# A change to a kernel

A Trainium2 kernel in raw Bass. Each change is traced through the code before it is run; then its result is given, and at the end why.

## The inputs

The reference program's inputs, by name, type and shape:

~~~text
L0_attn_x: float32 [4, 1024, 128]
L0_attn_qkv_w: float32 [128, 16, 192]
L0_attn_qkv_b: float32 [16, 192]
L0_attn_out_w: float32 [16, 64, 128]
L0_attn_out_b: float32 [128]
L0_ffn_w_gate: int32 [384, 128]
L0_ffn_w_up: int32 [384, 128]
L0_ffn_w_down: int32 [128, 384]
L1_attn_ln_w: float32 [128]
L1_attn_ln_b: float32 [128]
L1_attn_w_slow: float32 [128, 3088]
L1_attn_w_out: float32 [1024, 128]
L1_ffn_Wg: float32 [128, 8]
L1_ffn_W1: float32 [8, 128, 256]
L1_ffn_b1: float32 [8, 256]
L1_ffn_W2: float32 [8, 256, 128]
L1_ffn_b2: float32 [8, 128]
~~~

## The kernel

This version passes the check below. Parts that the changes do not touch are left out, as marked.

~~~python
from contextlib import ExitStack
import concourse.bass as bass
from concourse import mybir
F32 = mybir.dt.float32
F32R = mybir.dt.float32r
BF16 = mybir.dt.bfloat16
I32 = mybir.dt.int32
ALU = mybir.AluOpType
ACT = mybir.ActivationFunctionType
AX = mybir.AxisListType
P = 128
E = 128
B, S = 4, 1024
ROWS = S // P
H, D = 16, 64
PAIRS = H // 2
HID = 384
NHID = HID // P
X, XH, NXB = 8, 256, 2
TOP = 2
QG = 2
GB = ROWS // QG
EPS = 1e-5
SCALE = D ** -0.5
INT_SCALE = 1.0 / 127.0
MASKED = -0.7 * 3.4028234663852886e38
COLUMNS = 2 * H + X * NXB + 2
CREDIT = 1
SCORES = 2 * ROWS
FLIPS = GB + 2 * GB
def flips_before(qb):
    return qb if qb < GB else GB + 2 * (qb - GB)
def block_kernel(nc, x, qkv_w, qkv_b, out_w, out_b, w_gate, w_up, w_down, ln_w, ln_b, w_slow, w_out,
                 Wg, W1, b1, W2, b2, out):
    top = ExitStack()
    with top:
        def sem(name):
            return top.enter_context(nc.semaphore(name))
        def sbuf(name, shape, dt=F32, where=top):
            return where.enter_context(nc.sbuf_tensor(name, shape, dt))
        def psum(name, shape, dt=F32):
            return top.enter_context(nc.psum_tensor(name, shape, dt))
# ... lines 43 to 62 left out
def layer0(nc, sem, sbuf, kept, x, qkv_w, qkv_b, out_w, out_b, w_gate, w_up, w_down, ln_w, ln_b, w_slow, w_out, Wg, b1, b2, late):
# ... lines 64 to 67 left out
    with ctx:
        def sb(name, shape, dt=F32):
            return sbuf(name, shape, dt, ctx)
        ident_bf = sb("ident_bf", [P, P], BF16)
        mask = sb("mask", [P, P], BF16)
# ... lines 73 to 130 left out
        def group(qb):
            return qb // GB, (GB if qb < GB else 0)
        def columns_of(qb):
            half = 512 * (qb % 2) if qb < GB else 0
            return slice(half, half + P * (qb + 1))
        with nc.Block() as block:
            @block.sync
            def _(sp):
# ... lines 139 to 147 left out
                sp.dma_start(stage[2 * H:2 * H + X * NXB, :], b1.rearrange("x (j p) -> (x j) p", p=P)).then_inc(stage_loaded, 16)
                sp.dma_start(stage[COLUMNS - 2:COLUMNS - 1, :], ln_w.unsqueeze(0)).then_inc(stage_loaded, 16)
                sp.dma_start(stage[COLUMNS - 1:COLUMNS, :], ln_b.unsqueeze(0)).then_inc(stage_loaded, 16)
                sp.dma_start(outb_bc[:], out_b.unsqueeze(0).broadcast_to([P, E])).then_inc(small_loaded, 16)
                sp.dma_start(bv_bc[:].rearrange("p (h d) -> p h d", h=H),
                             qkv_b[:, 2 * D:3 * D].unsqueeze(0).broadcast_to([P, H, D])).then_inc(small_loaded, 16)
                with sp.Fori(0, B) as b:
                    with sp.Fori(0, PAIRS) as n:
# ... lines 156 to 161 left out
            def _(pool):
# ... lines 163 to 181 left out
                for c in range(3):
                    pool.dma_start(slow_sb[:, c, :].rearrange("p (h d) -> p h d", h=H),
                                   slow_v[:, :, c * D:(c + 1) * D]).then_inc(late_loaded, 16)
                pool.dma_start(beta_w[:].unsqueeze(2), slow_v[:, :, 3 * D:3 * D + 1],
                               allow_slow_non_contiguous=True).then_inc(late_loaded, 16)
                pool.dma_start(wout_sb[:], w_out.rearrange("(n p) e -> p n e", p=P)).then_inc(late_loaded, 16)
                pool.dma_start(wg_sb[:], Wg).then_inc(late_loaded, 16)
                pool.dma_start(b2_sb[:], b2).then_inc(late_loaded, 16)
                with pool.Fori(0, B) as b:
# ... lines 191 to 193 left out
                    pool.tensor_tensor(xn[:], xn_all[:, bass.ds(b, 1), :, :].rearrange("p a r e -> p (a r) e"),
                                       zero[:].unsqueeze(1).broadcast_to([P, ROWS, E]), ALU.add).then_inc(xn_placed, 1)
                    pool.wait_ge(small_loaded, 32)
                    pool.tensor_tensor(x1[:, bass.ds(b, 1), :, :].rearrange("p a r e -> p (a r) e"),
                                       x1[:, bass.ds(b, 1), :, :].rearrange("p a r e -> p (a r) e"),
                                       outb_bc[:].unsqueeze(1).broadcast_to([P, ROWS, E]), ALU.add).then_inc(xob_ready, 1)
                    with pool.Fori(0, PAIRS) as n:
                        pool.wait_ge(pair_loaded, 80 * (b * PAIRS + n + 1))
# ... lines 202 to 205 left out
            def _(act):
# ... lines 207 to 209 left out
                def keep_part(it, n, h, c):
                    act.wait_ge(proj_made, 4 * it + 2 * c + h + 1)
                    act.wait_ge(bq_scaled, 1)
                    bias = (bq8, bk)[c]
                    act.activation((q_st, k_hi)[c][h][:], pair[h][:], ACT.Identity, bias=bias[:, bass.ds(2 * n + h, 1)]
                                   ).then_inc(hi_kept, 1)
                def softmax(it, qb, h):
                    i = 2 * qb + h
                    act.wait_ge(max_ready, it * SCORES + i + 1)
                    act.activation(probs[:, h, qb % 2, 0:P * (qb + 1)], pair[h][:, columns_of(qb)], ACT.Exp,
                                   bias=neg_max[:, i:i + 1], accum_out=row_sum[:, i:i + 1]).then_inc(probs_ready, 1)
                def keep_flip(it, qb, h):
                    g, key0 = group(qb)
                    lo = 0 if g == 0 else GB
                    act.wait_ge(flipped1, it * FLIPS + flips_before(qb) + (h if g else 0) + 1)
                    at = P * (qb % GB)
                    act.activation(probs_T[:, h, key0 + lo:key0 + qb + 1, at:at + P],
                                   flip[1][:, 0:P * (qb + 1 - lo)].rearrange("p (k q) -> p k q", q=P),
                                   ACT.Copy).then_inc(flip1_kept, 1)
                def keep_recip(it, g):
                    act.wait_ge(recip_flipped, it * QG + g + 1 + CREDIT)
                    act.wait_ge(att_kept, it * QG + g + CREDIT)
                    act.activation(recip_T[:], misc[:], ACT.Copy).then_inc(recipT_kept, 1)
                def begin(it):
                    for qb in range(2):
                        for h in range(2):
                            softmax(it, qb, h)
# ... lines 237 to 264 left out
                with act.Fori(0, B) as b:
# ... lines 266 to 275 left out
                    with act.Fori(0, PAIRS - 1) as n:
                        unit(b * PAIRS + n, n, True)
                    unit(b * PAIRS + PAIRS - 1, PAIRS - 1, False)
            @block.vector
            def _(dve):
# ... lines 281 to 286 left out
                with dve.Fori(0, B) as b:
# ... lines 288 to 298 left out
                    for r in range(ROWS):
                        last = dve.tensor_scalar(xn_all[:, bass.ds(b, 1), r, :].rearrange("p a e -> p (a e)"), rows[r],
                                                 mv[:, r, 0:1], rstd[:, r:r + 1], ALU.subtract, ALU.mult)
                    last.then_inc(xn_ready, 1)
                dve.wait_ge(ints_loaded, 48)
# ... lines 304 to 313 left out
                def keep_rest(it, n, h, c):
                    dve.wait_ge(hi_kept, 4 * it + 2 * c + h + 1)
                    rows = slice(D, P) if c == 0 else slice(0, P)
                    bias = (bq8, bk)[c]
                    dve.scalar_tensor_tensor((q_st, k_lo)[c][h][rows, :], pair[h][rows, :], bias[rows, bass.ds(2 * n + h, 1)],
                                             (q_st, k_hi)[c][h][rows, :].bitcast(F32), ALU.add, ALU.subtract
                                             ).then_inc(lo_kept, 1)
                def maximum(it, qb, h):
                    i = 2 * qb + h
                    dve.wait_ge(scores_ready, it * SCORES + i + 1)
                    dve.tensor_reduce(out=neg_max[:, i:i + 1], in_=pair[h][:, columns_of(qb)], axis=AX.X,
                                      op=ALU.max, negate=True).then_inc(max_ready, 1)
                def keep_flip(it, qb, h):
                    g, key0 = group(qb)
                    hi = qb + 1 if g == 0 else GB
                    dve.wait_ge(flipped0, it * FLIPS + flips_before(qb) + (h if g else 0) + 1)
                    at = P * (qb % GB)
                    dve.tensor_copy(probs_T[:, h, key0:key0 + hi, at:at + P],
                                    flip[0][:, 0:P * hi].rearrange("p (k q) -> p k q", q=P)).then_inc(flip0_kept, 1)
                def invert(it, g):
                    dve.wait_ge(probs_ready, it * SCORES + 2 * GB * (g + 1) + CREDIT)
                    dve.wait_ge(recip_flipped, it * QG + g + CREDIT)
                    dve.reciprocal(recip[:], row_sum[:, 2 * GB * g:2 * GB * (g + 1)]).then_inc(recip_step, 1)
                    dve.wait_ge(recip_step, it * QG + g + 1)
                    dve.tensor_copy(recip_x[:], recip[:].unsqueeze(2).broadcast_to([P, 2 * GB, D])).then_inc(recip_ready, 1)
                def normalise(it, n, g):
                    dve.wait_ge(recipT_kept, it * QG + g + 1 + CREDIT)
                    dve.wait_ge(pv_ready, it * QG + g + 1)
                    dve.tensor_tensor(att_T[:, bass.ds(n, 1), 512 * g:512 * (g + 1)].rearrange("p a q -> p (a q)"),
                                      accum[:], recip_T[:], ALU.mult).then_inc(att_kept, 1)
                def begin(it, n):
                    for qb in range(2):
                        for h in range(2):
                            maximum(it, qb, h)
                    dve.wait_ge(v_made, it + 1 + CREDIT)
                    for f in range(2):
                        dve.tensor_tensor(v_sb[:, GB * f:GB * (f + 1), :], flip[f][:].rearrange("p (r d) -> p r d", r=GB),
                                          bv_bc[:, bass.ds(n * 2 * D, 2 * D)].unsqueeze(1).broadcast_to([P, GB, 2 * D]),
                                          ALU.add).then_inc(v_kept, 1)
                def unit(it, n, more):
# ... lines 354 to 360 left out
                    maximum(it, 4, 1)
                    invert(it, 0)
                    maximum(it, 5, 0)
                    normalise(it, n, 0)
# ... lines 365 to 371 left out
                    for h in range(2):
                        if more:
                            keep_rest(it + 1, n + 1, h, 0)
                        keep_flip(it, ROWS - 1, h)
                    invert(it, 1)
                    if more:
                        for h in range(2):
# ... lines 379 to 382 left out
                with dve.Fori(0, B) as b:
# ... lines 384 to 393 left out
                    with dve.Fori(0, PAIRS - 1) as n:
                        unit(b * PAIRS + n, n, True)
                    unit(b * PAIRS + PAIRS - 1, PAIRS - 1, False)
                    dve.wait_ge(xob_ready, b + 1)
                    for f in range(2):
# ... lines 399 to 402 left out
            def _(pe):
# ... lines 404 to 417 left out
                def project(it, h, c):
                    if c:
                        pe.wait_ge(lo_kept, 4 * it + h + 1)
                    for half in range(2):
                        last = pe.matmul(pair[h][:, 512 * half:512 * (half + 1)],
                                         lhsT=w_qk[:, c, h, :, :].rearrange("p c d -> p (c d)"),
                                         rhs=xnT[:, 512 * half:512 * (half + 1)], start=True, stop=True)
                    last.then_inc(proj_made, 1)
                def project_values(it):
                    for r in range(ROWS):
                        last = pe.matmul(flip[r // GB][:, P * (r % GB):P * (r % GB + 1)], lhsT=xnT[:, P * r:P * (r + 1)],
                                         rhs=w_v[:].rearrange("p h d -> p (h d)"), start=True, stop=True)
                    last.then_inc(v_made, 1)
                def score(it, qb, h):
                    if qb < 2:
                        pe.wait_ge(lo_kept, 4 * it + 2 + h + 1)
                    elif qb < GB:
                        pe.wait_ge(probs_ready, it * SCORES + 2 * (qb - 2) + h + 1 + CREDIT)
                    else:
                        pe.wait_ge(probs_ready, it * SCORES + 2 * (qb - 1) + h + 1 + CREDIT)
                    L = P * (qb + 1)
                    at = columns_of(qb).start
                    for lo in range(0, L, 512):
                        w = max(2 * P, min(512, L - lo))
                        for k, part in enumerate((k_hi, k_lo)):
                            pe.matmul(pair[h][:, at + lo:at + lo + w], lhsT=q_st[h][:, P * qb:P * (qb + 1)],
                                      rhs=part[h][:, lo:lo + w], start=k == 0, stop=k == 1 and lo + 512 < L)
                    pe.matmul(pair[h][:, at + L - P:at + L], lhsT=ident_bf[:], rhs=mask[:], start=False, stop=True
                              ).then_inc(scores_ready, 1)
                def flip_probs(it, qb, h):
                    pe.wait_ge(probs_ready, it * SCORES + 2 * qb + h + 1 + CREDIT)
                    at0 = it * FLIPS + flips_before(qb) + CREDIT
                    todo = [(h, at0, 0, qb + 1)] if qb < GB else [(0, at0 + h, 0, GB), (1, at0 + h, GB, qb + 1)]
                    for f, before, lo, hi in todo:
                        pe.wait_ge((flip0_kept, flip1_kept)[f], before)
                        for k in range(lo, hi):
                            last = pe.transpose(flip[f][:, P * (k - lo):P * (k - lo + 1)],
                                                probs[:, h, qb % 2, P * k:P * (k + 1)], ident[:])
                        last.then_inc((flipped0, flipped1)[f], 1)
                def flip_recip(it, g):
                    pe.wait_ge(recip_ready, it * QG + g + 1)
                    pe.wait_ge(recipT_kept, it * QG + g + CREDIT)
                    for qb in range(GB):
                        last = pe.transpose(misc[:, P * qb:P * (qb + 1)],
                                            recip_x[:, 2 * qb:2 * qb + 2, :].rearrange("p h d -> p (h d)"), ident[:])
                    last.then_inc(recip_flipped, 1)
                def weigh(it, g):
                    done = it * FLIPS + flips_before(GB * (g + 1)) + CREDIT
                    pe.wait_ge(flip0_kept, done)
                    pe.wait_ge(flip1_kept, done)
                    pe.wait_ge(att_kept, it * QG + g + CREDIT)
                    keys, key0 = GB * (g + 1), group(g * GB)[1]
                    for k in range(keys):
                        at = P * max(0, k - GB * g)
                        for h in range(2):
                            last = pe.matmul(accum[D * h:D * (h + 1), at:512], lhsT=v_sb[:, k, D * h:D * (h + 1)],
                                             rhs=probs_T[:, h, key0 + k, at:512], start=k == 0, stop=k == keys - 1)
                    last.then_inc(pv_ready, 1)
                def begin(it):
                    for qb in range(2):
                        for h in range(2):
                            score(it, qb, h)
                    project_values(it)
# ... lines 481 to 517 left out
                with pe.Fori(0, B) as b:
# ... lines 519 to 531 left out
                    for j in range(NHID):
                        for h, w_T in enumerate((gate_T, up_T)):
                            if j == 0:
                                pe.wait_ge(lo_kept, 4 * PAIRS * b + 2 + h + 1)
                            elif h == 0:
                                pe.wait_ge(silu_ready, b * NHID + j)
                            else:
                                pe.wait_ge(hid_kept, b * NHID + j + CREDIT)
                            for half in range(2):
                                last = pe.matmul(pair[h][:, 512 * half:512 * (half + 1)], lhsT=w_T[:, P * j:P * (j + 1)],
                                                 rhs=xnT[:, 512 * half:512 * (half + 1)], start=True, stop=True)
                            last.then_inc((gate_ready, up_ready)[h], 1)
                    pe.wait_ge(silu_ready, (b + 1) * NHID)
                    pe.wait_ge(hid_kept, (b + 1) * NHID + CREDIT)
                    begin(b * PAIRS)
                    with pe.Fori(0, PAIRS - 1) as n:
                        unit(b * PAIRS + n, True)
                    unit(b * PAIRS + PAIRS - 1, False)
                    pe.wait_ge(outw_loaded, 16)
                    pe.wait_ge(att_kept, (b + 1) * PAIRS * QG + CREDIT)
                    for r in range(ROWS):
                        dst = flip[r // GB][:, P * (r % GB):P * (r % GB + 1)]
                        for n2 in range(PAIRS):
                            pe.matmul(dst, lhsT=att_T[:, n2, P * r:P * (r + 1)], rhs=outw_sb[:, n2, :], start=n2 == 0, stop=False)
                        for j in range(NHID):
                            last = pe.matmul(dst, lhsT=hid_T[:, j, P * r:P * (r + 1)], rhs=down_T[:, P * j:P * (j + 1)],
                                             start=False, stop=j == NHID - 1)
                        if r % GB == GB - 1:
                            last.then_inc(branch_ready, 1)
def layer1(nc, sem, sbuf, kept, W1, W2, late, out):
# ... lines 562 to 564 left out
    HD = H * D
    PARTS = 3 * B
    XS = X // B
    PRODS = 2 * B - 1
    SUMS = B - 1
    STEPS = SUMS * (SUMS + 1) // 2 - SUMS
    HALVES = 2 * B
    ctx = ExitStack()
    with ctx:
        def sb(name, shape, dt=F32):
            return sbuf(name, shape, dt, ctx)
        w1_sb = sb("w1_sb", [P, X, XH])
        w2_sb = sb("w2_sb", [P, X, NXB, E])
# ... lines 578 to 584 left out
        h_T = sb("h_T", [P, B * P])
        small = sb("small", [P, B * (H + X)])
        sig = sb("sig", [P, 2, B * H])
        beta = sb("beta", [P, B, H])
        gate = sb("gate", [P, B, X])
        stat4 = sb("stat4", [P, 4, B])
        above = sb("above", [P, B, X, X])
        equal = sb("equal", [P, B, X, X])
# ... lines 593 to 606 left out
        U = sb("U", [P, B, B, H])
        tmp = sb("tmp", [P, B, B, H])
        M = sb("M", [P, B, H])
# ... lines 610 to 612 left out
        earlier_step, earlier_made = sem("earlier_step"), sem("earlier_made")
        u_cleared, norm_step, gate_step, row_step = sem("u_cleared"), sem("norm_step"), sem("gate_step"), sem("row_step")
        inv_step, varn_step = sem("inv_step"), sem("varn_step")
        varn_ready, rstdn_ready, varh_ready, rstdh_ready = sem("varn_ready"), sem("rstdn_ready"), sem("varh_ready"), sem("rstdh_ready")
        nrm_ready, hat_ready, resid_ready = sem("nrm_ready"), sem("hat_ready"), sem("resid_ready")
        nrm_flipped, hat_flipped, nrmT_kept, hT_kept = sem("nrm_flipped"), sem("hat_flipped"), sem("nrmT_kept"), sem("hT_kept")
        small_made, small_kept, beta_low, beta_exp = sem("small_made"), sem("small_kept"), sem("beta_low"), sem("beta_exp")
        logit_ready, gate_exp = sem("logit_ready"), sem("gate_exp_l1")
        score_ready, score_flipped, scoreT_kept = sem("score_ready"), sem("score_flipped"), sem("scoreT_kept")
        part_ready, low_ready, e_ready = sem("part_ready"), sem("low_ready"), sem("e_ready")
# ... lines 623 to 629 left out
        out_v = out.rearrange("s (t p) e -> t p s e", p=P)
        def heads(ap):
            return ap.rearrange("p (h d) -> p h d", h=H)
        def rows_of(t):
            return x1[:, :, bass.ds(t, 1), :].rearrange("p s a e -> p s (a e)")
        def row_of(t, s):
            return x1[:, s, bass.ds(t, 1), :].rearrange("p a e -> p (a e)")
        def tiles(engine, body):
            body(0, True, False)
            with engine.Fori(1, ROWS - 1) as t:
                body(t, False, False)
            body(ROWS - 1, False, True)
        with nc.Block() as block:
            @block.sync
            def _(sp):
                sp.dma_start(w1_sb[:], W1.rearrange("x e h -> e x h")).then_inc(experts_loaded, 16)
                sp.dma_start(w2_sb[:], W2.rearrange("x (j p) e -> p x j e", p=P)).then_inc(experts_loaded, 16)
                with sp.Fori(0, ROWS) as t:
                    sp.wait_ge(fin_ready, t + 1)
                    sp.dma_start(out_v[t], rows_of(t)).then_inc(stored, 16)
                sp.wait_ge(stored, 16 * ROWS)
            @block.gpsimd
            def _(pool):
# ... lines 653 to 656 left out
                def deviation(t, mv, rstd, ready, step, done):
                    pool.wait_ge(ready, t + 1)
                    pool.tensor_tensor(rstd[:], mv[:, :, 1], eps[:, 0:B], ALU.add).then_inc(varn_step, 1)
                    pool.wait_ge(varn_step, 2 * t + step)
                    pool.tensor_tensor(rstd[:], rstd[:], minus_half[:, 0:B], ALU.pow).then_inc(done, 1)
                def norm_deviation(t):
                    deviation(t, mv_n, rstd_n, varn_ready, 1, rstdn_ready)
                def hat_deviation(t):
                    deviation(t, mv_h, rstd_h, varh_ready, 2, rstdh_ready)
                def residual(t):
                    pool.wait_ge(nrm_ready, t + 1)
                    pool.wait_ge(earlier_made, 1)
                    pool.tensor_tensor(rows_of(t), nrm[:], rows_of(t), ALU.add).then_inc(resid_ready, 1)
                def products(t, s, first):
                    dst = prod[s % 2]
                    pool.wait_ge(qk_kept, 2 * (B * t + s + 1))
                    if s >= 2 or not first:
                        pool.wait_ge(prod_used, B * t + s - 1)
                    if s:
                        pool.tensor_tensor(dst[:, 0:s, :], ks[:, 0:s, :],
                                           ks[:, s:s + 1, :].broadcast_to([P, s, HD]), ALU.mult).then_inc(prod_ready, 1)
                    pool.tensor_tensor(dst[:, s:2 * s + 1, :], ks[:, 0:s + 1, :],
                                       qs[:, s % 2:s % 2 + 1, :].broadcast_to([P, s + 1, HD]), ALU.mult).then_inc(prod_ready, 1)
                def sums(t, r):
                    pool.wait_ge(terms_ready, B * t + r + 1)
                    rows = terms[r % 2]
                    for k in range(1, r + 1):
                        if k > 1:
                            pool.wait_ge(sum_step, STEPS * t + (r - 1) * (r - 2) // 2 + k - 1)
                        pool.tensor_tensor(rows[:, 0, :], rows[:, 0, :], rows[:, k, :], ALU.add
                                           ).then_inc(sum_ready if k == r else sum_step, 1)
                def tile(t, first, last):
                    if not first:
                        sums(t - 1, 2)
                    products(t, 0, first)
                    if not first:
                        sums(t - 1, 3)
                    if not last:
                        norm_deviation(t + 1)
                    products(t, 1, first)
                    products(t, 2, first)
                    if not last:
                        hat_deviation(t + 1)
                    sums(t, 1)
                    products(t, 3, first)
                    if not last:
                        residual(t + 1)
                norm_deviation(0)
# ... lines 705 to 710 left out
            def _(act):
                def begin(t):
                    act.wait_ge(nrm_flipped, t + 1)
                    act.activation(nrm_T[:], flip[0][:], ACT.Copy).then_inc(nrmT_kept, 1)
                    act.wait_ge(hat_flipped, t + 1)
                    act.activation(h_T[:], flip[1][:], ACT.Identity, bias=lnb_col, scale=lnw_col).then_inc(hT_kept, 1)
                    act.wait_ge(small_made, t + 1)
                    act.activation(small[:], flip[0][:, 0:B * (H + X)], ACT.Copy).then_inc(small_kept, 1)
                    act.wait_ge(small_kept, t + 1)
                    act.activation(sig[:, 0, :], small[:, 0:B * H], ACT.Relu, scale=-1.0).then_inc(beta_low, 1)
                    act.activation(sig[:, 1, :], small[:, 0:B * H], ACT.Abs).then_inc(beta_low, 1)
                    act.wait_ge(beta_low, 2 * t + 2)
                    act.activation(sig[:], sig[:], ACT.Exp, scale=-1.0).then_inc(beta_exp, 1)
                def gates(t):
                    act.wait_ge(logit_ready, t + 1)
                    act.activation(gate[:], gate[:], ACT.Exp).then_inc(gate_exp, 1)
                def exps(t, s, first):
                    for k in range(2):
                        act.wait_ge(part_ready, PARTS * t + 3 * s + k + 1)
                        if s or not first:
                            act.wait_ge(qk_kept, 2 * (B * t + s - 1) + k + 1)
                        act.activation(e_buf[:, k, :], pair[(3 * s + k) % 2][:], ACT.Relu, scale=-1.0).then_inc(low_ready, 1)
                        act.wait_ge(low_ready, 2 * (B * t + s) + k + 1)
                        act.activation(e_buf[:, k, :], e_buf[:, k, :], ACT.Exp, scale=-1.0).then_inc(e_ready, 1)
                def keep_values(t, s, first):
                    act.wait_ge(part_ready, PARTS * t + 3 * s + 3)
                    if s == 1 and not first:
                        act.wait_ge(terms_ready, B * t)
                    act.activation(vs[:, s, :] if s else v_next[:], pair[(3 * s + 2) % 2][:], ACT.Copy).then_inc(vs_kept, 1)
                    if s == 1:
                        act.wait_ge(vs_kept, B * t + 1)
                        act.activation(vs[:, 0, :], v_next[:], ACT.Copy).then_inc(v0_placed, 1)
                def relus(t, e, first):
                    for j in range(NXB):
                        act.wait_ge(hid_ready, X * NXB * t + NXB * e + j + 1)
                        if e >= 2 or not first:
                            act.wait_ge(y_ready, X * t + e - 1)
                        act.activation(hid[:, e % 2, j, :], flip[j][:], ACT.Relu,
                                       bias=b1_col[:, NXB * e + j:NXB * e + j + 1]).then_inc(hid_kept, 1)
                def keep_out(t, r):
                    for j in range(2):
                        act.wait_ge(out_flipped, HALVES * t + 2 * r + j + 1)
                        act.activation(outs_T[:, PAIRS // 2 * j:PAIRS // 2 * (j + 1), :].rearrange("p n q -> p (n q)"),
                                       flip[j][:], ACT.Copy).then_inc(outT_kept, 1)
                def keep_scores(t, first):
                    act.wait_ge(score_flipped, t + 1)
                    if not first:
                        act.wait_ge(attn_ready, t)
                    act.activation(score_T[:], flip[1][0:X, :], ACT.Copy).then_inc(scoreT_kept, 1)
                def tile(t, first, last):
                    for s in range(B):
                        keep_values(t, s, first)
                        if s < B - 1:
                            exps(t, s + 1, first)
                            relus(t, XS * (s + 1), first)
                        if s == 2:
                            keep_scores(t, first)
                        if s >= 2:
                            keep_out(t, s - 2)
                        elif not first:
                            keep_out(t - 1, s + 2)
                        if s < B - 1:
                            relus(t, XS * (s + 1) + 1, first)
                    if not last:
                        begin(t + 1)
                        exps(t + 1, 0, False)
                        for e in range(XS):
                            relus(t + 1, e, False)
                        gates(t + 1)
                begin(0)
                exps(0, 0, True)
                for e in range(XS):
                    relus(0, e, True)
                gates(0)
                tiles(act, tile)
                for r in range(2, B):
                    keep_out(ROWS - 1, r)
            @block.vector
            def _(dve):
                dve.memset(U[:], 0.0).then_inc(u_cleared, 1)
                dve.wait_ge(u_cleared, 1)
                def links(done, steps, t, total, before):
                    count = [0]
                    def link(op):
                        op.then_inc(done, 1)
                        count[0] += 1
                        assert count[0] <= steps
                        dve.wait_ge(done, total * t + before + count[0])
                    return link
                def statistics(src, mv, step, ready, t):
                    for s in range(B):
                        last = dve.bn_stats(stats1[:, s, :], src(s))
                    last.then_inc(norm_step, 1)
                    dve.wait_ge(norm_step, 2 * t + step)
                    dve.memset(eps[:, 0:B], EPS)
                    for s in range(B):
                        last = dve.bn_aggr(mv[:, s, :], stats1[:, s, :])
                    last.then_inc(ready, 1)
                def normalise(src, dst, mv, rstd, rstd_ready, done, t):
                    dve.wait_ge(rstd_ready, t + 1)
                    for s in range(B):
                        last = dve.tensor_scalar(dst[:, s, :], src(s), mv[:, s, 0:1], rstd[:, s:s + 1],
                                                 ALU.subtract, ALU.mult)
                    last.then_inc(done, 1)
                def norm_statistics(t):
                    statistics(lambda s: row_of(t, s), mv_n, 1, varn_ready, t)
                def norm(t):
                    normalise(lambda s: row_of(t, s), nrm, mv_n, rstd_n, rstdn_ready, nrm_ready, t)
                    dve.wait_ge(nrm_ready, t + 1)
                    statistics(lambda s: nrm[:, s, :], mv_h, 2, varh_ready, t)
                def norm_of_norm(t):
                    normalise(lambda s: nrm[:, s, :], hat, mv_h, rstd_h, rstdh_ready, hat_ready, t)
                def gates(t):
                    link = links(gate_step, GATES, t, GATES, 0)
                    mx, total, top_sum, inv = (stat4[:, k, :] for k in range(4))
                    def over(ap):
                        return ap.unsqueeze(2).broadcast_to([P, B, X])
                    logits = small[:, B * H:B * (H + X)].rearrange("p (s x) -> p s x", s=B)
                    dve.wait_ge(small_kept, t + 1)
                    link(dve.tensor_reduce(out=mx, in_=logits, axis=AX.X, op=ALU.max))
                    dve.tensor_tensor(gate[:], logits, over(mx), ALU.subtract).then_inc(logit_ready, 1)
                    dve.wait_ge(beta_exp, t + 1)
                    link(dve.tensor_scalar(sig[:, 1, :], sig[:, 1, :], 1.0, None, ALU.add))
                    link(dve.reciprocal(sig[:, 1, :], sig[:, 1, :]))
                    link(dve.tensor_tensor(beta[:].rearrange("p s h -> p (s h)"), sig[:, 0, :], sig[:, 1, :], ALU.mult))
                    dve.wait_ge(gate_exp, t + 1)
                    link(dve.tensor_reduce(out=total, in_=gate[:], axis=AX.X, op=ALU.add))
                    link(dve.reciprocal(inv, total))
                    link(dve.tensor_tensor(gate[:], gate[:], over(inv), ALU.mult))
                    mine = gate[:].unsqueeze(3).broadcast_to([P, B, X, X])
                    other = gate[:].unsqueeze(2).broadcast_to([P, B, X, X])
                    dve.tensor_tensor(above[:], other, mine, ALU.is_gt)
                    link(dve.tensor_tensor(equal[:], other, mine, ALU.is_equal))
                    dve.wait_ge(earlier_made, 1)
                    link(dve.tensor_tensor(equal[:], equal[:], earlier[:].unsqueeze(1).broadcast_to([P, B, X, X]), ALU.mult))
                    link(dve.tensor_tensor(above[:], above[:], equal[:], ALU.add))
                    link(dve.tensor_reduce(out=rank[:], in_=above[:], axis=AX.X, op=ALU.add))
                    link(dve.scalar_tensor_tensor(rank[:], rank[:], float(TOP), gate[:], ALU.is_lt, ALU.mult))
                    link(dve.tensor_reduce(out=top_sum, in_=rank[:], axis=AX.X, op=ALU.add))
                    link(dve.reciprocal(inv, top_sum))
                    dve.tensor_tensor(score[:], rank[:], over(inv), ALU.mult).then_inc(score_ready, 1)
                    dve.wait_ge(score_ready, t + 1)
                def keep(t, s, first):
                    for k, dst in enumerate((qs[:, s % 2, :], ks[:, s, :])):
                        if s == 0 and k == 1 and not first:
                            dve.wait_ge(prod_ready, PRODS * t)
                        dve.wait_ge(e_ready, 2 * (B * t + s) + k + 1)
                        dve.scalar_tensor_tensor(dst, pair[(3 * s + k) % 2][:], 0.0, e_buf[:, k, :],
                                                 ALU.max, ALU.add).then_inc(qk_kept, 1)
                def invert(t, s):
                    base = 3 * (B * t + s)
                    dve.wait_ge(qk_kept, 2 * (B * t + s + 1))
                    dve.tensor_reduce(out=inv_qk[:, s, 0, :], in_=heads(qs[:, s % 2, :]), axis=AX.X, op=ALU.add)
                    dve.tensor_reduce(out=inv_qk[:, s, 1, :], in_=heads(ks[:, s, :]), axis=AX.X, op=ALU.add).then_inc(inv_step, 1)
                    dve.wait_ge(inv_step, base + 1)
                    dve.reciprocal(inv_qk[:, s, :, :], inv_qk[:, s, :, :]).then_inc(inv_step, 1)
                    dve.wait_ge(inv_step, base + 2)
                    dve.tensor_tensor(U[:, s, s, :], inv_qk[:, s, 1, :], beta[:, s, :], ALU.mult).then_inc(inv_step, 1)
                    dve.wait_ge(inv_step, base + 3)
                    dve.scalar_tensor_tensor(decay[:, s, :], inv_qk[:, s, 1, :], -1.0, U[:, s, s, :], ALU.mult, ALU.mult)
                def gather(t, e):
                    dve.wait_ge(y_ready, X * t + e + 1)
                    if e == 0:
                        dve.wait_ge(resid_ready, t + 1)
                    for s in range(B):
                        last = dve.scalar_tensor_tensor(row_of(t, s), accum[:, P * s:P * (s + 1)], score[:, s, e:e + 1],
                                                        row_of(t, s), ALU.mult, ALU.add)
                    last.then_inc(y_kept, 1)
                def sum_products(t, r):
                    src = prod[r % 2]
                    dve.wait_ge(prod_ready, PRODS * t + 2 * r + 1)
                    if r:
                        dve.tensor_reduce(out=kk[:, 0:r, :], in_=src[:, 0:r, :].rearrange("p s (h d) -> p s h d", h=H),
                                          axis=AX.X, op=ALU.add)
                    dve.tensor_reduce(out=qk[:, 0:r + 1, :], in_=src[:, r:2 * r + 1, :].rearrange("p s (h d) -> p s h d", h=H),
                                      axis=AX.X, op=ALU.add).then_inc(prod_used, 1)
                def mixing(t, r):
                    link = links(row_step, LINKS[r], t, sum(LINKS), sum(LINKS[:r]))
                    dve.wait_ge(prod_used, B * t + r + 1)
                    if r:
                        link(dve.tensor_tensor(tmp[:, 0:r, 0:r, :], U[:, 0:r, 0:r, :],
                                               kk[:, 0:r, :].unsqueeze(2).broadcast_to([P, r, r, H]), ALU.mult))
                        if r > 1:
                            link(dve.tensor_reduce(out=U[:, r, 0:r, :], in_=tmp[:, 0:r, 0:r, :].rearrange("p s u h -> p u h s"),
                                                   axis=AX.X, op=ALU.add))
                        link(dve.tensor_tensor(U[:, r, 0:r, :], U[:, r, 0:r, :] if r > 1 else tmp[:, 0, 0:1, :],
                                               decay[:, r:r + 1, :].broadcast_to([P, r, H]), ALU.mult))
                    n = r + 1
                    link(dve.tensor_tensor(tmp[:, 0:n, 0:n, :], U[:, 0:n, 0:n, :],
                                           qk[:, 0:n, :].unsqueeze(2).broadcast_to([P, n, n, H]), ALU.mult))
                    if r:
                        link(dve.tensor_reduce(out=M[:, 0:n, :], in_=tmp[:, 0:n, 0:n, :].rearrange("p s u h -> p u h s"),
                                               axis=AX.X, op=ALU.add))
                    link(dve.tensor_tensor(M[:, 0:n, :], M[:, 0:n, :] if r else tmp[:, 0, 0:1, :],
                                           inv_qk[:, r, 0:1, :].broadcast_to([P, n, H]), ALU.mult))
                def row(t, r, first):
                    n = r + 1
                    dve.wait_ge(v0_placed, t + 1)
                    dve.wait_ge(vs_kept, B * t + max(n, 2))
                    if r >= 2 or not first:
                        dve.wait_ge(out_flipped, HALVES * t + 2 * (r - 1))
                    dve.tensor_tensor(terms[r % 2][:, 0:n, :].rearrange("p s (h d) -> p (s h) d", h=H),
                                      vs[:, 0:n, :].rearrange("p s (h d) -> p (s h) d", h=H),
                                      M[:, 0:n, :].rearrange("p s h -> p (s h)").unsqueeze(2).broadcast_to([P, n * H, D]),
                                      ALU.mult).then_inc(terms_ready, 1)
                def finish(t):
                    dve.wait_ge(y_kept, X * (t + 1))
                    dve.wait_ge(attn_ready, t + 1)
                    dve.tensor_tensor(rows_of(t), misc[:].rearrange("p (s e) -> p s e", s=B), rows_of(t), ALU.add
                                      ).then_inc(fin_ready, 1)
                def tile(t, first, last):
                    for s in range(B):
                        keep(t, s, first)
                        gather(t, XS * s)
                        if s == 0 and not first:
                            sum_products(t - 1, B - 1)
                            gather(t, 1)
                            mixing(t - 1, B - 1)
                            row(t - 1, B - 1, False)
                        if s == 2 and not first:
                            finish(t - 1)
                        if s == 3 and not last:
                            norm_of_norm(t + 1)
                        invert(t, s)
                        if s == 1 and not last:
                            norm_statistics(t + 1)
                        if s:
                            sum_products(t, s - 1)
                        if s or first:
                            gather(t, XS * s + 1)
                        if s == 2 and not last:
                            norm(t + 1)
                        if s:
                            mixing(t, s - 1)
                            row(t, s - 1, first)
                    if not last:
                        gates(t + 1)
                GATES, LINKS = 14, (2, 5, 6, 6)
                norm_statistics(0)
                norm(0)
                norm_of_norm(0)
                gates(0)
                tiles(dve, tile)
                sum_products(ROWS - 1, B - 1)
                mixing(ROWS - 1, B - 1)
                row(ROWS - 1, B - 1, False)
                finish(ROWS - 1)
            @block.tensor
            def _(pe):
                pe.wait_ge(late_loaded, 16 * 7)
                pe.wait_ge(experts_loaded, 32)
                def begin(t, very_first):
                    pe.wait_ge(nrm_ready, t + 1)
                    if not very_first:
                        pe.wait_ge(outT_kept, HALVES * (t - 1) + 3)
                    for s in range(B):
                        last = pe.transpose(flip[0][:, P * s:P * (s + 1)], nrm[:, s, :], ident[:])
                    last.then_inc(nrm_flipped, 1)
                    pe.wait_ge(hat_ready, t + 1)
                    if not very_first:
                        pe.wait_ge(outT_kept, HALVES * (t - 1) + 4)
                    for s in range(B):
                        last = pe.transpose(flip[1][:, P * s:P * (s + 1)], hat[:, s, :], ident[:])
                    last.then_inc(hat_flipped, 1)
                    pe.wait_ge(nrmT_kept, t + 1)
                    for s in range(B):
                        pe.matmul(flip[0][:, B * H + X * s:B * H + X * (s + 1)], lhsT=nrm_T[:, P * s:P * (s + 1)], rhs=wg_sb[:],
                                  start=True, stop=True)
                    pe.wait_ge(hT_kept, t + 1)
                    for s in range(B):
                        last = pe.matmul(flip[0][:, H * s:H * (s + 1)], lhsT=h_T[:, P * s:P * (s + 1)], rhs=beta_w[:],
                                         start=True, stop=True)
                    last.then_inc(small_made, 1)
                def project(t, s, c, first):
                    n = 3 * s + c
                    if c == 2:
                        pe.wait_ge(qk_kept, 2 * (B * t + s) + 1)
                    elif c == 1 and (s or not first):
                        pe.wait_ge(vs_kept, B * t + s)
                    elif c == 0 and (s or not first):
                        pe.wait_ge(qk_kept, 2 * (B * t + s))
                    for half in range(2):
                        last = pe.matmul(pair[n % 2][:, 512 * half:512 * (half + 1)], lhsT=h_T[:, P * s:P * (s + 1)],
                                         rhs=slow_sb[:, c, 512 * half:512 * (half + 1)], start=True, stop=True)
                    last.then_inc(part_ready, 1)
                def hidden(t, e, first):
                    for j in range(NXB):
                        if e == 0:
                            pe.wait_ge((small_kept, hT_kept)[j], t + 1)
                        elif e % XS and (e > 3 * XS or (e > XS and not first)):
                            pe.wait_ge(outT_kept, HALVES * t + 2 * (e // XS - 3) + j + 1)
                        else:
                            pe.wait_ge(hid_kept, X * NXB * t + NXB * (e - 1) + j + 1)
                        pe.matmul(flip[j][:], lhsT=w1_sb[:, e, P * j:P * (j + 1)], rhs=nrm_T[:], start=True,
                                  stop=True).then_inc(hid_ready, 1)
                def expert(t, e, first):
                    pe.wait_ge(hid_kept, X * NXB * t + NXB * (e + 1))
                    if e or not first:
                        pe.wait_ge(y_kept, X * t + e)
                    for s in range(B):
                        for j in range(NXB):
                            last = pe.matmul(accum[:, P * s:P * (s + 1)], lhsT=hid[:, e % 2, j, P * s:P * (s + 1)],
                                             rhs=w2_sb[:, e, j, :], start=j == 0, stop=j == NXB - 1)
                    last.then_inc(y_ready, 1)
                def flip_scores(t):
                    pe.wait_ge(score_ready, t + 1)
                    pe.wait_ge(hid_kept, NXB * (X * t + 3 * XS + 1))
                    for s in range(B):
                        last = pe.transpose(flip[1][0:X, P * s:P * (s + 1)], score[:, s, :], ident[:])
                    last.then_inc(score_flipped, 1)
                def flip_out(t, r, now, slot):
# ... lines 1022 to 1025 left out
                    for j in range(2):
                        if now is None:
                            pe.wait_ge(outT_kept, HALVES * t + 2 * (r - 1) + j + 1)
                        elif r == 0 and j == 1:
                            pe.wait_ge(scoreT_kept, t + 1)
                        else:
# ... lines 1032 to 1036 left out
                def join(t, r, first):
                    if r == 0:
                        pe.wait_ge(scoreT_kept, t + 1)
                        if not first:
                            pe.wait_ge(fin_ready, t)
                    dst = misc[:, P * r:P * (r + 1)]
                    pe.matmul(dst, lhsT=score_T[:, P * r:P * (r + 1)], rhs=b2_sb[:], start=True, stop=False)
                    pe.wait_ge(outT_kept, HALVES * t + 2 * (r + 1))
                    for n in range(PAIRS):
                        last = pe.matmul(dst, lhsT=outs_T[:, n, :], rhs=wout_sb[:, n, :], start=False, stop=n == PAIRS - 1)
                    if r == B - 1:
                        last.then_inc(attn_ready, 1)
                def start(t, first):
                    for c in range(2):
                        project(t, 0, c, first)
                    for e in range(XS):
                        hidden(t, e, first)
                    expert(t, 0, first)
                def tile(t, first, last):
                    for s in range(B):
                        project(t, s, 2, first)
                        if s < B - 1:
                            for c in range(2):
                                project(t, s + 1, c, first)
                        expert(t, XS * s + 1, first)
                        if s < B - 1:
                            hidden(t, XS * (s + 1), first)
                        if s == 2:
                            flip_scores(t)
                        if s >= 2:
                            flip_out(t, s - 2, t, s)
                        elif not first:
                            flip_out(t - 1, s + 2, t, s)
                        if s < B - 1:
                            hidden(t, XS * (s + 1) + 1, first)
                        if s >= 2:
                            join(t, s - 2, first)
                        elif not first:
                            join(t - 1, s + 2, False)
                        if s < B - 1:
                            expert(t, XS * (s + 1), first)
                    if not last:
                        begin(t + 1, False)
                        start(t + 1, False)
                begin(0, True)
                start(0, True)
                tiles(pe, tile)
                for r in range(2, B):
                    flip_out(ROWS - 1, r, None, None)
                    join(ROWS - 1, r, False)
_INS = ['L0_attn_x', 'L0_attn_qkv_w', 'L0_attn_qkv_b', 'L0_attn_out_w', 'L0_attn_out_b', 'L0_ffn_w_gate', 'L0_ffn_w_up',
        'L0_ffn_w_down', 'L1_attn_ln_w', 'L1_attn_ln_b', 'L1_attn_w_slow', 'L1_attn_w_out', 'L1_ffn_Wg', 'L1_ffn_W1',
        'L1_ffn_b1', 'L1_ffn_W2', 'L1_ffn_b2']
def kernel(**inputs):
    import numpy as np
    import concourse.bacc as bacc
    from concourse.bass_utils import run_bass_kernel_spmd
    nc = bacc.Bacc("TRN2", target_bir_lowering=False, num_devices=1)
    arrays, args = {}, []
    for name in _INS:
        a = np.ascontiguousarray(inputs[name])
        arrays[f"in_{name}"] = a
        args.append(nc.dram_tensor(f"in_{name}", a.shape, mybir.dt.from_np(a.dtype), kind="ExternalInput").ap())
    out = nc.dram_tensor("out_0", (B, S, E), F32, kind="ExternalOutput").ap()
    block_kernel(nc, *args, out)
    r = run_bass_kernel_spmd(nc, [arrays], core_ids=[0])
    return r.results[0]["out_0"]
~~~

## The check

Each version is built for the chip and then run in the instruction-level simulator with its race detector on. The run must end, and the outputs must be finite and agree with the reference within bounds. A version can fail by a data race, a semaphore race, a deadlock, NaN or inf, wrong values, a read of memory that it has not written, or a refusal by the build. The simulator fills memory that was never written with NaN and refuses most reads of bytes that still belong to an earlier tile.

## Change 1, to the kernel above

~~~diff
--- before.py
+++ after.py
@@ -820,19 +820,23 @@
                     statistics(lambda s: nrm[:, s, :], mv_h, 2, varh_ready, t)
                 def norm_of_norm(t):
                     normalise(lambda s: nrm[:, s, :], hat, mv_h, rstd_h, rstdh_ready, hat_ready, t)
-                def gates(t):
-                    link = links(gate_step, GATES, t, GATES, 0)
-                    mx, total, top_sum, inv = (stat4[:, k, :] for k in range(4))
-                    def over(ap):
-                        return ap.unsqueeze(2).broadcast_to([P, B, X])
-                    logits = small[:, B * H:B * (H + X)].rearrange("p (s x) -> p s x", s=B)
+                GATES, LINKS = 14, (2, 5, 6, 6)
+                def over(ap):
+                    return ap.unsqueeze(2).broadcast_to([P, B, X])
+                def logits(t):
+                    link = links(gate_step, 4, t, GATES, 0)
+                    mx = stat4[:, 0, :]
+                    z = small[:, B * H:B * (H + X)].rearrange("p (s x) -> p s x", s=B)
                     dve.wait_ge(small_kept, t + 1)
-                    link(dve.tensor_reduce(out=mx, in_=logits, axis=AX.X, op=ALU.max))
-                    dve.tensor_tensor(gate[:], logits, over(mx), ALU.subtract).then_inc(logit_ready, 1)
+                    link(dve.tensor_reduce(out=mx, in_=z, axis=AX.X, op=ALU.max))
+                    dve.tensor_tensor(gate[:], z, over(mx), ALU.subtract).then_inc(logit_ready, 1)
                     dve.wait_ge(beta_exp, t + 1)
                     link(dve.tensor_scalar(sig[:, 1, :], sig[:, 1, :], 1.0, None, ALU.add))
                     link(dve.reciprocal(sig[:, 1, :], sig[:, 1, :]))
                     link(dve.tensor_tensor(beta[:].rearrange("p s h -> p (s h)"), sig[:, 0, :], sig[:, 1, :], ALU.mult))
+                def gates(t):
+                    link = links(gate_step, GATES - 4, t, GATES, 4)
+                    total, top_sum, inv = (stat4[:, k, :] for k in range(1, 4))
                     dve.wait_ge(gate_exp, t + 1)
                     link(dve.tensor_reduce(out=total, in_=gate[:], axis=AX.X, op=ALU.add))
                     link(dve.reciprocal(inv, total))
@@ -920,7 +924,8 @@
                                       ).then_inc(fin_ready, 1)
                 def tile(t, first, last):
                     for s in range(B):
-                        keep(t, s, first)
+                        if s:
+                            keep(t, s, first)
                         gather(t, XS * s)
                         if s == 0 and not first:
                             sum_products(t - 1, B - 1)
@@ -931,7 +936,12 @@
                             finish(t - 1)
                         if s == 3 and not last:
                             norm_of_norm(t + 1)
-                        invert(t, s)
+                        if s:
+                            invert(t, s)
+                        elif first:
+                            invert(t, 0)
+                        if s == 1 and not first:
+                            invert(t, 0)
                         if s == 1 and not last:
                             norm_statistics(t + 1)
                         if s:
@@ -944,11 +954,14 @@
                             mixing(t, s - 1)
                             row(t, s - 1, first)
                     if not last:
+                        logits(t + 1)
+                        keep(t + 1, 0, False)
                         gates(t + 1)
-                GATES, LINKS = 14, (2, 5, 6, 6)
                 norm_statistics(0)
                 norm(0)
                 norm_of_norm(0)
+                logits(0)
+                keep(0, 0, True)
                 gates(0)
                 tiles(dve, tile)
                 sum_products(ROWS - 1, B - 1)
~~~

### Trace

1. Hunks in order, no judgement.
 - Hunk 1: `gates(t)` on the Vector queue is split into `logits(t)` (small, stat4[0], gate, sig, beta; `gate_step`, `logit_ready`) and `gates(t)` (gate, above, equal, rank, stat4[1..3], score). `GATES, LINKS` and `over` move up.
 - Hunk 2: in `tile`, `keep(t, s, first)` runs only for s > 0 (qs, ks, pair; `e_ready`, `prod_ready`, `qk_kept`).
 - Hunk 3: `invert(t, 0)` stays at s = 0 only in the first tile. Otherwise it is issued at s = 1, below `invert(t, s)` (inv_qk, U, decay; `inv_step`).
 - Hunk 4: `logits(t + 1)`, `keep(t + 1, 0, False)`, `gates(t + 1)` end a tile, and the prologue gets `logits(0)`, `keep(0, 0, True)`, `gates(0)`.

2. Does the split keep the count of `gate_step`? `logits` has four links: the max, the add of 1.0, the reciprocal and the beta product. `gates` has total, inv, gate, equal, equal again, above, rank, rank again, top_sum and inv, which is ten. With `before` 0 and then 4, tile t waits for 14t+1..14t+4 and then 14t+5..14t+14. The asserts allow 4 and `GATES - 4` = 10. The three views unpacked from `range(1, 4)` are the same stat4 columns as before. The names are bound before any call. The count closes.

3. Can `keep(0, 0, True)` be met ahead of `gates(0)`? It waits `e_ready` >= 1 and 2. ScalarE runs `begin(0)`, then `exps(0, 0, True)`, which needs `part_ready` 1 and 2. TensorE gives those in `start(0, True)` with no wait for c = 0 or 1. `begin` on ScalarE waits for nothing from `logits`. ScalarE's `gates(0)` waits `logit_ready` 1, issued earlier by `logits(0)`. Before that, `relus(0, 0..1)` need `hid_ready`, whose TensorE waits are `small_kept`, `hT_kept` and `hid_kept`. No cycle.

4. Can the steady `keep(t + 1, 0, False)` hang? Take t = 0, so its tile is 1. For k = 0 it needs `e_ready` 9. ScalarE's exps(1, 0) waits `part_ready` 13, given by TensorE's project(1, 0, 0), and `qk_kept` 7, and project(1, 0, 0) waits `qk_kept` 8, both given by keep(0, 3). project(1, 0, 1) waits `vs_kept` 4, given by keep_values(0, 3). For k = 1 the Vector queue waits `prod_ready` >= 7. GpSimd reaches products(0, 3) after sums(0, 1), which needs `terms_ready` 2 from row(0, 1) at s = 2, and it waits `prod_used` 2 and `qk_kept` 8. All of these precede the tile's tail. This keep is satisfiable.

5. Does the early keep overwrite live data? It writes qs slot 0 and ks[0] for the next tile. Slot 0 was last read by invert(t, 2) and by GpSimd's products(t, 2). The latter is covered at s = 3 by sum_products(t, 2), which waits `prod_ready` 7t+5. ks[0] is read by products(t, 3), covered by the wait for 7(t+1). GpSimd may now start products(t+1, 0) sooner. Its destination prod[0] is guarded by `prod_used` 4t+3, which sum_products(t, 2) gives, and prod[1] still holds row 3 for the later sum_products(t, 3). TensorE may likewise refill pair[0] on `qk_kept` 8(t+1)+1, the read's own completion. Ordered.

6. Is beta present for the delayed invert? `logits(t + 1)` writes beta after invert(t, 3) has read the previous one, and its last link waits for completion. invert(t+1, 0) comes later in either position. qs slot 0 also survives until keep(t+1, 2), so its inputs are alive at s = 1. The data side closes.

7. Does `inv_step` still count in order? One `invert` sets `base = 3 * (B * t + s)`, increments at the second reduce, waits `base + 1`, increments at the reciprocal, waits `base + 2`, increments at the U product and waits `base + 3`. Three increments per call, on the Vector queue itself.
 - Tile 0: s = 0 takes the `elif first` branch, base 0, count goes 0 to 3. s = 1: base 3, waits 4, 5, 6. s = 2: 7, 8, 9. s = 3: 10, 11, 12. The `if s == 1 and not first` line is skipped. Count 12 at the end, and tile 0 runs.
 - Tile 1 (first trip of the loop, first = False), s = 0: neither branch runs, count stays 12.
 - Tile 1, s = 1: `if s: invert(t, s)` comes first, so invert(1, 1) is issued before invert(1, 0). Its base is 3 * (4 + 1) = 15. The second reduce brings the count to 13. The next line is `dve.wait_ge(inv_step, base + 1)`, which needs 16.

8. Could anything supply the missing three? They belong to invert(1, 0), which sits behind this wait in the same instruction stream. The printed uses of `inv_step` are all inside `invert`. A hidden increment from another engine would have to add exactly what the moved call supplies. In the old order base is 12t, 12t+3 and so on, which exactly matches three per call, so nothing extra is implied. The Trainium skill states that each engine has its own instruction stream and that engines synchronize only through semaphores, so a queue standing at its own wait cannot reach the later increment.

9. Who stops with it? After the wait fails, gather(1, 3), mixing(1, 0) and row(1, 0) are never issued. `y_kept` stops at 8 + 3 = 11, so TensorE's expert(1, 4), which waits `y_kept` 12, stands. `fin_ready` is never raised even once, because finish(0) is at s = 2 of tile 1. The Sync queue then waits at `sp.wait_ge(fin_ready, t + 1)` with t = 0, and no output row is ever stored.

10. Might another failure come before? At s = 0 of tile 1 the Vector queue runs gather(1, 0), sum_products(0, 3), gather(1, 1), mixing(0, 3) and row(0, 3). mixing(0, 3) reads U and inv_qk[3] for tile 0, untouched by the skipped invert. Its link total is 19 with 13 before, unchanged. Then keep(1, 1) and gather(1, 2) run with ordinary waits. No new tile, operand kind or space is added, so no build rule is newly touched. The left-out bodies of `unit`, `flip_out`, `block_kernel` and `kernel` are partly unseen, and the verdict does not rest on them.

11. Ranking: the count of `inv_step` in tile 1 is a certain self-block on every schedule (13 present, 16 required). The early keep, the riskiest-looking move, is closed by the `prod_ready` and `e_ready` waits. The forecast is a hang of the Vector queue in tile 1, followed by all the others.

Verdict before the run: it deadlocks (chance of passing: 2 in 100).

### Result

The version deadlocked.

~~~text
DeadlockException: Deadlock detected!
simulate(): machine quiescent with 40 timeline(s) still parked — deadlock:
  core 0 I-2145: parked on SemWait { wait: SyncWait { sync_type: semaphore, id: 160, ant_name: Some("varn_ready"), wait_mode: sem_ge_reg, wait_value: None, wait_reg: Some("Pool_tmp_2142") }, receive_overhead_ns: 35 }
  core 0 I-2531: parked on SemWait { wait: SyncWait { sync_type: semaphore, id: 180, ant_name: Some("part_ready"), wait_mode: sem_ge_reg, wait_value: None, wait_reg: Some("Activation_tmp_2528") }, receive_overhead_ns: 8 }
  core 0 I-3190: parked on SemWait { wait: SyncWait { sync_type: semaphore, id: 158, ant_name: Some("inv_step"), wait_mode: sem_ge_reg, wait_value: None, wait_reg: Some("DVE_tmp_3187") }, receive_overhead_ns: 7 }
  core 0 I-4176: parked on SemWait { wait: SyncWait { sync_type: semaphore, id: 189, ant_name: Some("y_kept"), wait_mode: sem_ge_reg, wait_value: None, wait_reg: Some("PE_tmp_4173") }, receive_overhead_ns: 29 }
[cut]
~~~

## Trying a fix

Steps 7 and 8 found this fault: I-3190 parks on `inv_step` and I-4176 on `y_kept`, step 9's consequence; the message prints no counts and is cut. Repair must issue `invert(t, 0)` before `invert(t, 1)`, restoring 12t, 12t+3 while keeping it delayed to s = 1.

~~~diff
--- before.py
+++ after.py
@@ -937,10 +937,8 @@
                         if s == 3 and not last:
                             norm_of_norm(t + 1)
-                        if s:
-                            invert(t, s)
-                        elif first:
-                            invert(t, 0)
                         if s == 1 and not first:
                             invert(t, 0)
+                        if s or first:
+                            invert(t, s)
                         if s == 1 and not last:
                             norm_statistics(t + 1)
~~~

In every tile `invert` now runs for s = 0, 1, 2, 3, so three increments per call meet each `base`. `beta`, `ks[0]` and qs slot 0 are still intact at s = 1, and `mixing(t, 0)` comes later. The remaining risk is a race from the early `keep(t + 1, 0, False)` which the hang hid, but `qk_kept`, `prod_ready` and `prod_used` order its readers and writers, so a pass is likely. Chance of passing: 91 in 100.

The patched version passed the check.

The run confirms that issuing `invert(t, 0)` ahead of `invert(t, 1)` lets the program finish with correct values, and the early `keep(t + 1, 0, False)` raised no race; the patched version was not run on a chip. The patch cures the fault by order alone. It adds no wait and gives up no part of the change, since the first `invert` still stands at s = 1 after tile 0.

## Why change 1 failed

A wait on a semaphore that only its own queue raises, at a value that counts the calls issued so far from (t, s), is right only if the calls are issued in the order that the value counts. The kernel before the change called `invert(t, s)` at every s, which kept that order. The rule comes from the code's arithmetic and from the Trainium skill's overview, by which each engine has its own instruction stream. On a chip. The unpatched version would hang at the same wait (not run).

The trace in hindsight. Steps 7 and 8 decided it, and they hold. One remark in step 10 is false: it counts `kernel` among the partly unseen bodies, but `kernel` is printed in full. Nothing rests on it. Recounted and found right: four plus ten gate links, `prod_ready` 7 for the steady `keep` of tile 1, 7t+5 for `sum_products(t, 2)`, and link total 19 with 13 before.

The early `keep(t + 1, 0, False)` of steps 4 and 5 remains in the patched version, so the simulator raises nothing against it. Step 8 argued from the old count that no increment hides in the left-out lines; the result bears that out.

To carry over. When a call that waits on its own queue's semaphore at a value computed from its indices is delayed, list the calls in their new issue order and check two things for each wait, in the first trip and in the steady one. Its value must not exceed the increments issued before it, where no other queue raises the semaphore, and, where no explicit drain or earlier wait already covers the result, it must still count the increment of the instruction whose result is needed or, as with the second reduce in `invert`, that of a later compute instruction or drain on the same queue. The value may be lower than the increments issued so far, as in `act.wait_ge(vs_kept, B * t + 1)`, which follows the increment to `B * t + 2` on the same queue.
